# A change to a kernel

A Trainium2 kernel in Tile. Each change is traced through the code before it is run; then its result is given, and at the end why.

## The inputs

The reference program's inputs, by name, type and shape:

~~~text
x: float32 [1, 2048, 256]
ctx_1024: float32 [1, 1601, 256]
mask_Bx1xSxS2_bf0: bool [1, 1, 2048, 1601]
g_xattn: float32 [2]
g_ffn: float32 [2]
L0_xattn_wq_w: float32 [256, 256]
L0_xattn_wq_b: float32 [256]
L0_xattn_wk_w: float32 [256, 256]
L0_xattn_wk_b: float32 [256]
L0_xattn_wv_w: float32 [256, 256]
L0_xattn_wv_b: float32 [256]
L0_xattn_wo_w: float32 [256, 256]
L0_xattn_wo_b: float32 [256]
L0_xattn_ln_g: float32 [256]
L0_xattn_ln_b: float32 [256]
L0_ffn_w_gate: int32 [768, 256]
L0_ffn_w_up: int32 [768, 256]
L0_ffn_w_down: int32 [256, 768]
L1_xattn_Wq: float32 [256, 256]
L1_xattn_bq: float32 [256]
L1_xattn_Wk: float32 [256, 256]
L1_xattn_bk: float32 [256]
L1_xattn_Wv: float32 [256, 256]
L1_xattn_bv: float32 [256]
L1_xattn_Wo: float32 [256, 256]
L1_xattn_bo: float32 [256]
L1_ffn_gate_w: float32 [64, 256]
L1_ffn_gate_bias: float32 [64]
L1_ffn_Wg: float32 [64, 176, 256]
L1_ffn_Wu: float32 [64, 176, 256]
L1_ffn_Wd: float32 [64, 256, 176]
L1_ffn_Sg: float32 [352, 256]
L1_ffn_Su: float32 [352, 256]
L1_ffn_Sd: float32 [256, 352]
~~~

## The kernel

This version passes the check below. Parts that the changes do not touch are left out, as marked.

~~~python
from contextlib import ExitStack
import concourse.bass as bass
import concourse.tile as tile
from concourse import mybir
from concourse._compat import with_exitstack
F32 = mybir.dt.float32
I32 = mybir.dt.int32
U32 = mybir.dt.uint32
U8 = mybir.dt.uint8
AF = mybir.ActivationFunctionType
ALU = mybir.AluOpType
AX = mybir.AxisListType
PSUM = bass.MemoryType.PSUM
DRAM = bass.MemoryType.DRAM
P = 128
T = 2048
NK = 1601
D = 256
H = 16
HD = 16
TB = 512
NTB = T // TB
# ... lines 23 to 28 stand in the diff
E = 64
NG = 8
TOPG = 4
I = 176
SI = 2 * I
# ... lines 34 to 37 left out
SCH = [(0, P), (P, P), (2 * P, SI - 2 * P)]
# ... lines 39 to 44 left out
def bc(ap, axis, n):
    x = ap.unsqueeze(axis)
    shape = list(x.shape)
    shape[axis] = n
    return x.to_broadcast(shape)
@with_exitstack
def flamingo_kernel(ctx: ExitStack, tc: tile.TileContext, a: dict, out: bass.AP):
    nc = tc.nc
    cp = ctx.enter_context(tc.tile_pool(name="cp", bufs=1, side="left"))
    small = ctx.enter_context(tc.tile_pool(name="small", bufs=4, side="left"))
    dram = ctx.enter_context(tc.tile_pool(name="dram", bufs=1, space=DRAM))
    consts = cp.tile([P, C_ALL], F32, name="consts")
    rows = cp.tile([P, R_ALL], F32, name="rows")
    cols = cp.tile([P, 10], F32, name="cols")
    xres = cp.tile([P, T // P, D], F32, name="xres")
    pen = cp.tile([P, T // P], F32, name="pen")
    th = cp.tile([P, 4], F32, name="th")
    wgate = cp.tile([P, 2, E], F32, name="wgate")
    swg = cp.tile([P, 2, SI], F32, name="swg")
    swu = cp.tile([P, 2, SI], F32, name="swu")
    swd = cp.tile([P, len(SCH), D], F32, name="swd")
    ids = cp.tile([P, NJ, P], I32, name="ids")
    rws = cp.tile([P, NJ, P], F32, name="rws")
    tes = cp.tile([1, P], I32, name="tes")
    count = cp.tile([1, 1], I32, name="count")
    nc.sync.dma_start(consts, a["consts"])
    nc.sync.dma_start(cols, a["cols"])
    nc.scalar.dma_start(rows, a["rows"].partition_broadcast(P))
    ident = consts[:, C_ID : C_ID + P]
# ... lines 74 to 80 stand in the diff
    def blk(tb):
        return slice(4 * tb, 4 * tb + 4)
    def toks(tb):
        return slice(tb * TB, (tb + 1) * TB)
    def layernorm_pieces(src, dst, table=False):
        g = src.shape[1]
# ... lines 87 to 90 left out
        def spread(i0):
            for i in range(i0, i0 + 2):
                nc.vector.bn_stats(st[:, i, :], src[:, i, :])
                nc.vector.bn_aggr(mv[:, i, :], st[:, i, :])
        def apply():
# ... lines 96 to 99 left out
            if table:
                nc.scalar.activation(t, v, AF.Sqrt)
                nc.vector.reciprocal(y, t)
                steps = 1
            else:
                nc.vector.tensor_scalar(t.bitcast(I32), v.bitcast(I32), 1, None, ALU.logical_shift_right)
                nc.vector.tensor_scalar(y.bitcast(I32), t.bitcast(I32), -1.0, float(0x5F3759DF), ALU.mult, ALU.add)
                steps = 3
            nc.vector.tensor_scalar(v, v, -0.5, None, ALU.mult)
            for i in range(steps):
                nc.vector.tensor_mul(t, y, y)
                nc.vector.tensor_mul(t, t, v)
                nc.vector.scalar_tensor_tensor(rstd if i == steps - 1 else y, t, 1.5, y, ALU.add, ALU.mult)
            if table:
                for i in range(g):
                    nc.vector.tensor_scalar(
                        dst[:, i, :], src[:, i, :], mv[:, i, 0:1], rstd[:, i : i + 1], ALU.subtract, ALU.mult
                    )
            else:
                nc.vector.scalar_tensor_tensor(shift, mv[:, :, 0], -1.0, rstd, ALU.mult, ALU.mult)
        def write(i0):
            for i in range(i0, i0 + 2):
                nc.scalar.activation(
# ... lines 123 to 132 stand in the diff
        g = src.shape[1]
        for i in range(g):
            nc.tensor.transpose(ps[:, i * P : (i + 1) * P], src[:, i, k * P : (k + 1) * P], ident)
        if k == 0 and not both:
            nc.vector.tensor_copy(dst[:, k, :], ps[:, : g * P])
        else:
            nc.scalar.copy(dst[:, k, :], ps[:, : g * P])
    def transpose_block(src, dst, psum):
        for k in range(2):
            transpose_half(src, dst, psum, k)
    xtab = dram.tile([T + P, D], F32, name="xtab")
    lists = dram.tile([(E + 1) * T, 2], F32, name="lists")
    sums = [dram.tile([T + P, D], F32, name=f"sums{j}") for j in range(2)]
    ebase = cp.tile([P, E], F32, name="ebase")
# ... lines 147 to 157 left out
    def init_lists(init):
# ... lines 159 to 168 left out
        )
        nc.scalar.dma_start(xtab[T:, :], nothing)
        nc.scalar.dma_start(sums[0][T:, :], nothing)
        nc.scalar.dma_start(sums[1].rearrange("(n p) d -> p n d", p=P), bc(nothing, 1, T // P + 1))
# ... lines 173 to 179 stand in the diff
            sc = st["sc"] = tile_([E], "sc")
            nc.vector.tensor_scalar_add(sc, away, 1.0)
            nc.vector.reciprocal(sc, sc)
            choice = st["choice"] = tile_([E], "choice")
            nc.vector.scalar_tensor_tensor(choice, sc, -1e30, bc(row(R_GB, E), 1, g), ALU.max, ALU.add)
# ... lines 185 to 187 left out
        def best(i):
            for f in range(NG):
                nc.vector.max(st["top"][:, i, f, :], st["choice"][:, i, f * 8 : (f + 1) * 8])
        def groups():
# ... lines 192 to 194 left out
            ahead = st["ahead"] = tile_([NG, NG], "ahead")
            tie = tile_([NG, NG], "tie")
            other, own = bc(gs, 2, NG), bc(gs, 3, NG)
# ... lines 198 to 201 left out
        def mask():
# ... lines 203 to 208 left out
        def eight():
            masked = st["masked"]
            rest = tile_([E], "rest")
# ... lines 212 to 219 left out
        def before():
# ... lines 221 to 228 left out
        def places():
            place = st["place"]
            nc.vector.tensor_mul(place, place, taken[:, slice(n0, n0 + g), :])
            at = st["at"] = tile_([8], "at")
            for i in range(g):
                nc.vector.max(at[:, i, :], place[:, i, :])
            slot = st["slot"] = tile_([8], "slot", I32)
            nc.vector.tensor_scalar(slot, at, -1.0, None, ALU.add)
            pair = st["pair"] = tile_([8, 2], "pair")
# ... lines 238 to 244 left out
        def same():
            eq = st["same"] = tile_([8, E], "same")
            nc.vector.tensor_tensor(eq, bc(st["place"], 2, 8), bc(st["at"], 3, E), ALU.is_equal)
        def own():
            nc.vector.tensor_mul(st["same"], st["same"], bc(st["w"], 2, 8))
        def sort():
            w8 = st["w8"] = tile_([8], "w8")
            nc.vector.reduce_sum(w8, st["same"], axis=AX.X)
        def weights():
# ... lines 254 to 256 left out
            rec = tile_([], "rec8")
# ... lines 258 to 260 left out
            if not paced:
                nc.vector.tensor_mul(st["pair"][:, :, :, 1], st["w8"], bc(rec, 2, 8))
        def put(i, ks):
            for k in ks:
                if paced:
                    nc.scalar.activation(
                        st["pair"][:, i, k, 1:2], st["w8"][:, i, k : k + 1], AF.Copy, scale=st["rec"][:, i : i + 1]
                    )
                ins = nc.gpsimd.indirect_dma_start(
                    out=lists,
                    out_offset=bass.IndirectOffsetOnAxis(ap=st["slot"][:, i, k : k + 1].bitcast(U32), axis=0),
                    in_=st["pair"][:, i, k, :],
                    in_offset=None,
                )
# ... lines 275 to 291 stand in the diff
        return main + [(1, lambda i=i: put(i, range(8))) for i in range(g)], []
# ... lines 293 to 303 stand in the diff
        ) as psA:
            wq0 = wA.tile([P, 2, D], F32, name="wq0")
            wo0 = wA.tile([P, 2, D], F32, name="wo0")
            kvm = wA.tile([P, 2, P], F32, name="kvm")
# ... lines 308 to 310 left out
            def psum():
                return psA.tile([P, TB], F32, tag="ps", name="ps")
            with tc.tile_pool(name="kv", bufs=1, side="left") as kv, tc.tile_pool(
                name="psKV", bufs=1, space=PSUM
            ) as psKV:
                cT = kv.tile([P, 2, NK], F32, name="cT")
                wkv0 = kv.tile([P, 2, 2 * D], F32, name="wkv0")
                wk1 = kv.tile([P, 2, NQ * P], F32, name="wk1")
# ... lines 319 to 324 left out
                nc.sync.dma_start(wk1, a["wk1"].rearrange("(k p) o -> p k o", p=P))
                for tb in range(NTB):
                    nc.sync.dma_start(
                        xres[:, blk(tb), :], a["x"][toks(tb), :].rearrange("(n p) d -> p n d", p=P)
# ... lines 329 to 341 stand in the diff
                    nc.gpsimd.dma_start(
                        mk[:, :, :NK], a["mask"][toks(tb), :].rearrange("(n p) s -> p n s", p=P)
                    )
                    anym = small.tile([P, 4], F32, tag="anym")
                    nc.vector.tensor_reduce(anym, mk.bitcast(I32), axis=AX.X, op=ALU.max)
                    nc.vector.tensor_scalar(anym, anym, 0.0, SENTINEL, ALU.not_equal, ALU.mult)
                    nc.vector.tensor_scalar(pen[:, blk(tb)], anym, 1e10, None, ALU.mult)
                ktv = [psKV.tile([P, P], F32, name=f"ktv{h}") for h in range(2)]
                def ktv_step(t):
                    ks = KT[t][1]
                    for h in range(2):
                        nc.tensor.matmul(
                            ktv[h],
                            kv0[:ks, t, h * P : (h + 1) * P],
# ... lines 356 to 379 left out
                for h in range(2):
                    nc.vector.scalar_tensor_tensor(kvm[:, h, :], ktv[h], 0.25, blkmask, ALU.mult, ALU.mult)
                for q in range(NQ):
                    for k0, ks in KCH:
                        ps = psum()
                        for k in range(2):
                            nc.tensor.matmul(
                                ps[:, :ks],
                                wk1[:, k, q * P : (q + 1) * P],
                                cT[:, k, k0 : k0 + ks],
                                start=(k == 0),
                                stop=(k == 1),
                            )
# ... lines 393 to 398 stand in the diff
                    nc.vector.tensor_scalar(w, wi, 1.0 / 127.0, None, ALU.mult)
            with tc.tile_pool(name="bA", bufs=2, side="left") as bA:
                init_lists(bA)
                xn0 = [None] * NTB
                xnT0 = [None] * NTB
                def project(tb):
                    qT = bA.tile([P, 2, TB], F32, tag="qT", name="qT")
                    cxT = bA.tile([P, 2, TB], F32, tag="cxT", name="cxT")
                    for h in range(2):
                        ps = psum()
                        for k in range(2):
                            nc.tensor.matmul(
                                ps,
                                wq0[:, k, h * P : (h + 1) * P],
                                xnT0[tb][:, k, :],
                                start=(k == 0),
                                stop=(k == 1),
                            )
                        nc.scalar.activation(qT[:, h, :], ps, AF.Identity, bias=bq0[:, h : h + 1])
                    for h in range(2):
                        ps = psum()
                        nc.tensor.matmul(ps, kvm[:, h, :], qT[:, h, :], start=True, stop=True)
                        nc.scalar.copy(cxT[:, h, :], ps)
                    return cxT
# ... lines 423 to 446 left out
                def norm2(tb):
                    xn = bA.tile([P, 4, D], F32, tag="yA", name="xn2")
                    layernorm(xres[:, blk(tb), :], xn)
                    xnT = bA.tile([P, 2, TB], F32, tag="xnT", name="xnT2", bufs=3)
                    transpose_block(xn, xnT, psum)
                    return xnT
                def gate_up(xnT):
                    hT = []
                    for c in range(NHC):
                        pg, pu = psum(), psum()
# ... lines 457 to 467 left out
                def down(tb, hT):
                    for i in range(4):
                        ps = psum()
                        for c in range(NHC):
                            nc.tensor.matmul(
                                ps[:, :D],
                                hT[c][:, i * P : (i + 1) * P],
                                wd[:, c, :],
                                start=(c == 0),
                                stop=(c == NHC - 1),
                            )
                        n = 4 * tb + i
                        nc.vector.scalar_tensor_tensor(
                            xres[:, n, :], ps[:, :D], th[:, 1:2], xres[:, n, :], ALU.mult, ALU.add
                        )
# ... lines 483 to 485 left out
                    xnT0[tb] = bA.tile([P, 2, TB], F32, tag="xnT", name="xnT0", bufs=3)
# ... lines 487 to 491 left out
                for tb in range(NTB):
                    nxt = norm2(tb + 1) if tb + 1 < NTB else None
                    down(tb, gate_up(xnT2))
                    xnT2 = nxt
        cp2 = ctx.enter_context(tc.tile_pool(name="cp2", bufs=1, side="left"))
        xnT4 = cp2.tile([P, 2, T], F32, name="xnT4")
        with tc.tile_pool(name="bB", bufs=2, side="left") as bB, tc.tile_pool(
            name="psS", bufs=3, space=PSUM
        ) as psS, tc.tile_pool(name="psM", bufs=2, space=PSUM) as psM, tc.tile_pool(
            name="psV", bufs=1, space=PSUM
        ) as psV, tc.manual_schedule(engines={nc.tensor.engine, nc.vector.engine, nc.scalar.engine, nc.sync.engine}):
            def psm():
                return psS.tile([P, TB], F32, tag="pss", name="psm")
            def pair():
                return psM.tile([P, 2, TB], F32, tag="psm2", name="psm2")
# ... lines 507 to 530 stand in the diff
                    return t[:, q, :], lambda x: x
                return (
                    t[:, 2 * (q % 2) : 2 * (q % 2) + 2, part_of(u, 0)[1]],
                    lambda x: x.rearrange("p (h n) -> p h n", h=2),
                )
            class Max:
                def __init__(self, u, qT):
                    self.u, self.qT = u, qT
# ... lines 539 to 548 stand in the diff
                        KTa[r, q, k0 : k0 + ks],
                        start=True,
                        stop=True,
                    )
                def half(self, j0):
                    group = self.groups[0]
# ... lines 555 to 577 stand in the diff
                def alone(self):
                    for j0 in (0, 2):
                        job, reduce = self.half(j0)
                        job(j0)
                        job(j0 + 1)
                        reduce()
                def finish(self):
                    qm = bB.tile([P, TB], F32, tag="qm", name="qm")
                    def reduce():
                        nc.vector.reduce_max(
                            self.pad.rearrange("p i (j r) -> p i j r", r=32)[:, :, :, HD], self.part, axis=AX.X
                        )
                    def turn():
                        ps = psm()
                        for i in range(4):
# ... lines 593 to 599 stand in the diff
                    ps = psm()
                    for i in range(4):
                        nc.tensor.matmul(
                            ps[:, 4 * i : 4 * i + 4], av[:, i * P : (i + 1) * P], sel[:, 0:P:32], start=True, stop=True
                        )
                    nc.vector.reciprocal(rec, ps[:, :16].rearrange("p (i j) -> p i j", j=4))
                wide = bB.tile([P, 4, 4, 32], F32, tag="wide", name="wide", bufs=1)
                def widen():
                    nc.scalar.copy(wide, bc(rec, 3, 32))
                def scale():
                    ps = psm()
                    for i in range(4):
# ... lines 612 to 638 stand in the diff
                these = slice(n0 * P, (n0 + g) * P)
                def gate():
                    ps = psm()
                    for i in range(g):
                        n = n0 + i
                        for k in range(2):
                            nc.tensor.matmul(
                                ps[:, i * E : (i + 1) * E],
                                xnT4[:, k, n * P : (n + 1) * P],
                                wgate[:, k, :],
                                start=(k == 0),
                                stop=(k == 1),
                            )
                    nc.scalar.activation(
# ... lines 653 to 661 stand in the diff
                    (3, gate),
                ]
# ... lines 664 to 689 stand in the diff
                        )
                    def add():
                        nc.vector.scalar_tensor_tensor(
                            o[0][:, i, :], ps[:, :D], th[:, 3:4], xres[:, 4 * tb + i, :], ALU.mult, ALU.add
                        )
# ... lines 695 to 705 stand in the diff
                    cnt = bB.tile([P, E], F32, name="cnt", bufs=1)
                    nc.vector.tensor_sub(cnt, carry, ebase)
                    ps = psm()
                    nc.tensor.matmul(ps[:E, :P], cnt, ones, start=True, stop=True)
                    nt = st["nt"] = bB.tile([E, P], F32, name="nt", bufs=1)
                    nc.vector.tensor_scalar(nt, ps[:E, :P], 0.0, None, ALU.is_gt)
                    for j in range(1, T // S):
                        nc.vector.scalar_tensor_tensor(nt, ps[:E, :P], float(j * S * P), nt, ALU.is_gt, ALU.add)
                def experts():
                    notafter = bB.tile([E, E], F32, name="notafter", bufs=1)
                    nc.vector.tensor_add(notafter, earlier[:E, :E], ident[:E, :E])
                    ps = psm()
                    nc.tensor.matmul(ps[:, :E], st["nt"], notafter, start=True, stop=True)
                    upto = bB.tile([P, E], F32, name="upto", bufs=1)
                    nc.vector.tensor_copy(upto, ps[:, :E])
                    nc.vector.tensor_copy(count, upto[0:1, E - 1 : E])
                    done = bB.tile([P, E], F32, name="done", bufs=1)
                    nc.vector.tensor_scalar(done, upto, pidx, None, ALU.is_le)
                    te = st["te"] = bB.tile([P, 1], F32, name="te", bufs=1)
                    nc.vector.reduce_sum(te, done, axis=AX.X)
                    nc.vector.tensor_mul(done, done, upto)
                    first = bB.tile([P, 1], F32, name="first", bufs=1)
                    nc.vector.reduce_max(first, done, axis=AX.X)
                    at = bB.tile([P, 1], F32, name="at1", bufs=1)
                    nc.vector.tensor_sub(at, pidx, first)
                    nc.vector.scalar_tensor_tensor(at, te, float(T // S), at, ALU.mult, ALU.add)
                    ati = lists_at["ati"] = bB.tile([P, 1], I32, name="ati", bufs=1)
                    nc.vector.tensor_scalar(ati, at, float(E * T // S), None, ALU.min)
                    nc.vector.tensor_scalar(te, te, float(E - 1), None, ALU.min)
                def turn():
                    ps = psm()
                    nc.tensor.transpose(ps[:1, :P], st["te"], ident)
                    nc.vector.tensor_copy(tes, ps[:1, :P])
                return [(1, numbers), (1, experts), (1, turn)]
            lists_at = {}
            def read_lists():
# ... lines 742 to 749 left out
                def turn(j, c, dst):
                    ps = psm()
                    nc.tensor.transpose(ps[:, :P], gotv[:, j, :, c], ident)
                    nc.vector.tensor_copy(dst[:, j, :], ps[:, :P])
                return [
                    lambda j=j, c=c, dst=dst: turn(j, c, dst) for c, dst in ((0, ids), (1, rws)) for j in range(NJ)
                ]
# ... lines 757 to 773 stand in the diff
                ahead.alone()
            atTs = {}
            class Chain:
                def __init__(self):
                    self.pieces, self.since = [], -99
                def add(self, pieces):
# ... lines 780 to 805 stand in the diff
            def weighted(u, t, es, half):
                ks = KT[t][1]
                if t == 0 and half == 0:
                    pvs[u] = psV.tile([P, TB], F32, tag="pv", name="pv")
                cs = slice(half * TB // 2, (half + 1) * TB // 2)
                for j in range(4):
                    nc.tensor.matmul(
                        pvs[u][32 * j : 32 * j + 32, cs],
                        Va[:ks, t, 4 * part_of(u, half)[0] + j, :],
                        es[j][:ks, cs],
                        start=(t == 0 and half == 0),
                        stop=(t == NKT - 1 and half == 1),
                    )
# ... lines 819 to 825 stand in the diff
                    if tb < NTB - 1 and q == NQ - 1:
                        give(tb, range(4), True)
                    elif tb == NTB - 1 and q % 2 == 1:
                        give(tb, range(q - 1, q + 1), q < NQ - 1)
            def give(tb, tiles, paced):
                n0 = 4 * tb + tiles[0]
                away, rest = norm4(n0, len(tiles))
                rest = finish_block(tb, atTs[tb], tiles) + rest
                for i in range(0, len(tiles), 2):
                    main, later = route(n0 + i, 2, away[:, i : i + 2, :], bB, psm, paced)
                    rest += main + ([(1, lambda x=later: puts.add(x))] if later else [])
                norms.add([(0, lambda: giving.add(rest))])
# ... lines 838 to 847 stand in the diff
                tb, q = divmod(u, NQ)
                for t in range(NKT):
                    if t == 6 and q == 1 and tb + 1 < NTB:
                        asking.add(block_queries(tb + 1))
                    if ahead is not None and not ahead.groups:
                        qms[u + 1], last = ahead.finish()
                        maxima.add(last)
                        ahead = None
# ... lines 856 to 889 stand in the diff
                for _ in range(between.get(n, 0)):
                    step()
            assert not puts.pieces
            while steps or late is not None:
                step()
            for piece in read_lists():
                piece()
    wE = ctx.enter_context(tc.tile_pool(name="wE", bufs=6, side="right"))
    bE = ctx.enter_context(tc.tile_pool(name="bE", bufs=3, side="left"))
# ... lines 899 to 902 left out
    tiles = {}
# ... lines 904 to 911 left out
        for name, c0, i0, n in (("Wg", 0, 0, I), ("Wu", I, IA, I - IA), ("Wu", 2 * I - IA, 0, IA)):
# ... lines 913 to 930 left out
    def turn(t, xg):
        ps = fixed("pxt", t, 2, lambda n: psX.tile([P, 2, S], F32, tag="px", name=n))
# ... lines 933 to 938 left out
    def up(t, xT, wgu):
        pab = fixed("pab", t, 2, lambda n: psAB.tile([P, 2, S], F32, tag="pab", name=n))
        pc = fixed("pc", t, 2, lambda n: psC.tile([P, S], F32, tag="pc", name=n))
        for dst, c0, n in ((pab[:IA, 0, :], 0, IA), (pc, IA, P), (pab[:IA, 1, :], 2 * I - IA, IA)):
            for k in range(2):
                nc.tensor.matmul(dst, wgu[:, k, c0 : c0 + n], xT[:, k, :], start=(k == 0), stop=(k == 1))
        h = fixed("hE", t, 3, lambda n: bE.tile([P, 2, S], F32, name=n, bufs=1))
        s = fixed("sE", t, 3, lambda n: bE.tile([P, 2, S], F32, name=n, bufs=1))
        IC = I - IA
        nc.scalar.activation(s[:IA, 0, :], pab[:IA, 0, :], AF.Silu)
        nc.scalar.activation(s[:IC, 1, :], pc[:IC], AF.Silu)
        nc.vector.tensor_mul(h[:IA, 0, :], s[:IA, 0, :], pab[:IA, 1, :])
        nc.vector.tensor_mul(h[:IC, 1, :], s[:IC, 1, :], pc[IC:])
        return h
    def down(t, h, wd):
        py = fixed("py", t, 2, lambda n: psY.tile([P, NJ, D], F32, tag="py", name=n))
        for j in range(NJ):
            for c, n in enumerate((IA, I - IA)):
                nc.tensor.matmul(
                    py[:, j, :], h[:n, c, j * P : (j + 1) * P], wd[:n, c, :], start=(c == 0), stop=(c == 1)
                )
        y = fixed("yE", t, 3, lambda n: bE.tile([P, NJ, D], F32, name=n, bufs=1))
        for j in range(NJ):
            nc.vector.tensor_scalar(y[:, j, :], py[:, j, :], rws[:, j, t : t + 1], None, ALU.mult)
            nc.gpsimd.indirect_dma_start(
                out=sums[j],
                out_offset=bass.IndirectOffsetOnAxis(ap=ids[:, j, t : t + 1].bitcast(U32), axis=0),
                in_=y[:, j, :],
                in_offset=None,
                compute_op=ALU.add,
            )
    n = nc.values_load(count, min_val=0, max_val=NT)
    with tc.manual_schedule(), ExitStack() as ifs:
        ws, xgs, xTs, hs = {}, {}, {}, {}
# ... lines 973 to 984 left out
    parts = [bE.tile([P, 2, 4, D], F32, tag="oF", name="oF", bufs=NTB) for _ in range(NTB)]
    with tc.manual_schedule(engines={nc.vector.engine, nc.scalar.engine, nc.sync.engine}):
        for tb in range(NTB):
# ... lines 988 to 991 left out
        for tb in range(NTB):
# ... lines 993 to 996 left out
def _layouts(x):
# ... lines 998 to 1033 left out
    cols = np.concatenate(
# ... lines 1035 to 1041 left out
    wo1 = np.zeros((H, 32, D), f)
# ... lines 1043 to 1086 left out
~~~

## The check

Each version is built for the chip and then run in the instruction-level simulator with its race detector on. The run must end, and the outputs must be finite and agree with the reference within bounds. A version can fail by a data race, a semaphore race, a deadlock, NaN or inf, wrong values, a read of memory that it has not written, or a refusal by the build. The simulator fills memory that was never written with NaN and refuses most reads of bytes that still belong to an earlier tile. Tile gives a tile its slot at its first write; tiles of one tag take their slots in the order in which the code first writes them, while other ready work may be reordered; a deadlock over slots is found when the kernel is built.

## Change 1, to the kernel above

~~~diff
--- before.py
+++ after.py
@@ -23,6 +23,7 @@
 NQ = 4
 KT = [(i * P, min(P, NK - i * P)) for i in range((NK + P - 1) // P)]
 NKT = len(KT)
+TAIL = NK - 3 * TB
 KCH = [(0, 512), (512, 512), (1024, 512), (1536, NK - 1536)]
 HID = 768
 NHC = HID // P
@@ -74,7 +75,8 @@
     blkmask = consts[:, C_BLK : C_BLK + P]
     sel = consts[:, C_SEL : C_SEL + P]
     tri = consts[:, C_TRI : C_TRI + NG * NG].rearrange("p (g f) -> p g f", f=NG)
-    bq0, bqp, bkp = cols[:, 0:2], cols[:, 2:6], cols[:, 6:10]
+    bq0, bkp = cols[:, 0:2], cols[:, 6:10]
+    bq1 = cp.tile([P, 2], F32, name="bq1")
     nc.scalar.activation(th, rows[:, R_G : R_G + 4], AF.Tanh)
     def row(start, n=D):
         return rows[:, start : start + n]
@@ -123,10 +125,10 @@
                     dst[:, i, :], src[:, i, :], AF.Identity, bias=shift[:, i : i + 1], scale=rstd[:, i : i + 1]
                 )
         pairs = range(0, g, 2)
-        pieces = [*[(1, lambda i=i: spread(i)) for i in pairs], (1, apply)]
+        pieces = [*[(1, lambda i=i: spread(i), 1.2) for i in pairs], (1, apply, 1.9)]
         return pieces if table else [*pieces, *[(1 if i else 2, lambda i=i: write(i)) for i in pairs]]
     def layernorm(src, dst):
-        for _, piece in layernorm_pieces(src, dst, True):
+        for _, piece, *_ in layernorm_pieces(src, dst, True):
             piece()
     def transpose_half(src, dst, psum, k, both=False):
         ps = psum()
@@ -173,7 +175,7 @@
     def route(n0, g, away, pool, psum, paced):
         def tile_(shape, name, dtype=F32):
             return pool.tile(
-                [P, g, *shape], dtype, tag=name, name=name, bufs=2 if name in ("slot", "pair", "w8", "rec8") else 1
+                [P, g, *shape], dtype, tag=name, name=name, bufs=3 if name in ("slot", "pair", "w8", "rec8") else 1
             )
         st = {}
         def choose():
@@ -275,17 +277,17 @@
                 tc.declare_no_dep(ins.ins, group="put", reason="slots are distinct")
                 tc.add_to_no_dep_group("put", ins.ins)
         main = [
-            (2, choose),
-            *[(1, lambda i=i: best(i)) for i in range(g)],
-            (1, groups),
-            (1, mask),
-            (1, eight),
-            (2, before),
-            (1, places),
-            (1, same),
-            (2, own),
-            (2, sort),
-            (2, weights),
+            (2, choose, 1.6),
+            *[(1, lambda i=i: best(i), 0.7) for i in range(g)],
+            (1, groups, 1.4),
+            (1, mask, 1.0),
+            (1, eight, 1.6),
+            (2, before, 0.9),
+            (1, places, 0.5),
+            (1, same, 1.2),
+            (2, own, 1.2),
+            (2, sort, 1.2),
+            (2, weights, 0.6),
         ]
         if paced:
             return main, [(2, lambda i=i, k=k: put(i, [k])) for i in range(g) for k in range(8)]
@@ -293,11 +295,12 @@
     with tc.tile_pool(name="att", bufs=1, side="right") as att:
         KTa = att.tile([P, NQ, NK], F32, name="KTa")
         Va = att.tile([P, NKT, H, 32], F32, name="Va")
-        wq1 = att.tile([P, 2, NQ * P], F32, name="wq1")
-        wo1 = att.tile([P, NQ, D], F32, name="wo1")
+        wq1 = att.tile([P, 2, D], F32, name="wq1")
+        wo1 = att.tile([P, 2, D], F32, name="wo1")
+        KTt = att.tile([P, NQ, 2 * TAIL], F32, name="KTt")
         maxpad = [att.tile([P, 4, P], F32, name=f"maxpad{i}") for i in range(2)]
         nc.gpsimd.memset(Va, 1.0)
-        for m in maxpad:
+        for m in [*maxpad, KTt]:
             nc.gpsimd.memset(m, 0.0)
         with tc.tile_pool(name="wA", bufs=1, side="left") as wA, tc.tile_pool(
             name="psA", bufs=6, space=PSUM
@@ -329,13 +332,23 @@
                     )
                 nc.sync.dma_start(wq0, a["wq0"].rearrange("(k p) o -> p k o", p=P))
                 nc.sync.dma_start(wo0, a["wo0"].rearrange("(k p) o -> p k o", p=P))
-                nc.sync.dma_start(wq1, a["wq1"].rearrange("(k p) o -> p k o", p=P))
-                nc.sync.dma_start(wo1, a["wo1"].rearrange("(q p) o -> p q o", p=P))
                 nc.sync.dma_start(wgate, a["wgate"].rearrange("(k p) o -> p k o", p=P))
                 nc.sync.dma_start(swg, a["Sg"].rearrange("(k p) i -> p k i", p=P))
                 nc.sync.dma_start(swu, a["Su"].rearrange("(k p) i -> p k i", p=P))
                 for c, (i0, n) in enumerate(SCH):
                     nc.sync.dma_start(swd[:n, c, :], a["Sd"][i0 : i0 + n, :])
+                for k in range(2):
+                    nc.sync.dma_start(
+                        wq1[:, k, :].rearrange("p (h r) -> p h r", r=HD),
+                        a["wq1"][k * P : (k + 1) * P, :].rearrange("p (h r) -> p h r", r=32)[:, :, :HD],
+                    )
+                for n in range(P // HD):
+                    nc.sync.dma_start(
+                        bq1[n * HD : (n + 1) * HD, :], a["cols"][n % 4 * 32 : n % 4 * 32 + HD, 2 + n // 4 : 6 : 2]
+                    )
+                for h in range(H):
+                    k, n = divmod(h, P // HD)
+                    nc.sync.dma_start(wo1[n * HD : (n + 1) * HD, k, :], a["wo1"][32 * h : 32 * h + HD, :])
                 for tb in range(NTB):
                     mk = kv.tile([P, 4, 1604], U8, tag="mk", name="mk", bufs=1)
                     nc.gpsimd.memset(mk[:, :, NK:1604], 0)
@@ -393,6 +406,9 @@
                         nc.scalar.activation(
                             KTa[:, q, k0 : k0 + ks], ps[:, :ks], AF.Identity, bias=bkp[:, q : q + 1]
                         )
+                for j in range(4):
+                    r = slice(32 * j, 32 * j + 32)
+                    nc.scalar.copy(KTt[r, :, j % 2 * TAIL : (j % 2 + 1) * TAIL], KTa[r, :, 3 * TB :])
                 for name, w, n in (("wg", wg, HID), ("wu", wu, HID), ("wd", wd, D)):
                     wi = kv.tile(list(w.shape), I32, tag="wi", name="wi", bufs=1)
                     nc.scalar.dma_start(wi, a[name].rearrange("(k p) o -> p k o", p=P))
@@ -507,24 +523,32 @@
             def queries(tb, qT):
                 xn = bB.tile([P, 4, D], F32, tag="xnB", name="xnB")
                 xnT = bB.tile([P, 2, TB], F32, tag="xnTB", name="xnTB", bufs=1)
-                def project(q):
+                qc = bB.tile([P, 2, TB], F32, tag="qc", name="qc", bufs=1)
+                def project(c):
                     ps = psm()
                     for k in range(2):
                         nc.tensor.matmul(
-                            ps, wq1[:, k, q * P : (q + 1) * P], xnT[:, k, :], start=(k == 0), stop=(k == 1)
-                        )
-                    nc.scalar.activation(qT[:, q, :], ps, AF.Identity, bias=bqp[:, q : q + 1])
+                            ps, wq1[:, k, c * P : (c + 1) * P], xnT[:, k, :], start=(k == 0), stop=(k == 1)
+                        )
+                    nc.scalar.activation(qc[:, c, :], ps, AF.Identity, bias=bq1[:, c : c + 1])
+                    for n in range(P // HD):
+                        q, j = divmod(c * P // HD + n, 4)
+                        nc.sync.dma_start(qT[32 * j : 32 * j + HD, q, :], qc[n * HD : (n + 1) * HD, c, :])
                 return [
                     *layernorm_pieces(xres[:, blk(tb), :], xn),
                     (2, lambda: transpose_half(xn, xnT, psm, 0, True)),
                     (2, lambda: transpose_half(xn, xnT, psm, 1, True)),
-                    *[(3 if q == 0 else 2, lambda q=q: project(q)) for q in range(NQ)],
+                    *[(3 if c == 0 else 2, lambda c=c: project(c)) for c in range(2)],
                 ]
             def part_of(u, half):
                 tb, q = divmod(u, NQ)
                 if tb < NTB - 1:
                     return q, slice(half * TB // 2, (half + 1) * TB // 2)
                 return 2 * (q % 2) + half, slice(q // 2 * TB // 2, (q // 2 + 1) * TB // 2)
+            def parts(u):
+                if u // NQ < NTB - 1:
+                    return [(u % NQ, slice(0, TB), slice(0, TB))]
+                return [(*part_of(u, h), slice(h * TB // 2, (h + 1) * TB // 2)) for h in range(2)]
             def of_unit(u, t):
                 tb, q = divmod(u, NQ)
                 if tb < NTB - 1:
@@ -539,10 +563,12 @@
                     self.pad = maxpad[u % 2]
                     self.part = bB.tile([P, 4, 4, 4], F32, tag="part", name="part")
                     self.groups = [(i, c) for i in range(4) for c in range(3)] + [None]
+                def at(self, i):
+                    q, cs = part_of(self.u, i // 2)
+                    return q, cs.start + i % 2 * P
                 def mm(self, out, i, j, k0, ks):
                     r = slice(32 * j, 32 * j + 32)
-                    q, cs = part_of(self.u, i // 2)
-                    n0 = cs.start + i % 2 * P
+                    q, n0 = self.at(i)
                     nc.tensor.matmul(
                         out,
                         self.qT[r, q, n0 : n0 + P],
@@ -555,23 +581,30 @@
                     if j0 == 2:
                         self.groups.pop(0)
                     ps = pair()
-                    n = NK - 3 * TB
                     heads = slice(j0, j0 + 2)
                     def job(j):
                         if group is not None:
                             i, c = group
                             self.mm(ps[:, j - j0, :], i, j, c * TB, TB)
-                        else:
-                            for i in range(4):
-                                self.mm(ps[:, j - j0, i * n : (i + 1) * n], i, j, 3 * TB, n)
+                            return
+                        r = slice(32 * j0, 32 * j0 + 64)
+                        for i in range(2):
+                            q, n0 = self.at(2 * (j - j0) + i)
+                            nc.tensor.matmul(
+                                ps[:, j - j0, i * 2 * TAIL : (i + 1) * 2 * TAIL],
+                                self.qT[r, q, n0 : n0 + P],
+                                KTt[r, q, :],
+                                start=True,
+                                stop=True,
+                            )
                     def reduce():
                         if group is not None:
                             i, c = group
                             nc.vector.reduce_max(self.part[:, i, heads, c], ps, axis=AX.X)
                         else:
                             nc.vector.reduce_max(
-                                self.part[:, :, heads, 3].rearrange("p i j -> p j i"),
-                                ps[:, :, : 4 * n].rearrange("p j (i k) -> p j i k", k=n),
+                                self.part[:, :, heads, 3].rearrange("p (b i) j -> p b i j", b=2),
+                                ps[:, :, : 4 * TAIL].rearrange("p b (i j k) -> p b i j k", i=2, j=2),
                                 axis=AX.X,
                             )
                     return job, reduce
@@ -593,7 +626,7 @@
                             nc.tensor.transpose(ps[:, i * P : (i + 1) * P], self.pad[:, i, :], ident)
                         mine, like = of_unit(self.u, self.qT)
                         nc.vector.tensor_add(like(qm), mine, like(ps))
-                    return qm, [(1, reduce), (2, turn)]
+                    return qm, [(1, reduce, 0.2), (2, turn, 0.7)]
             def normalise(u, av, atT):
                 rec = bB.tile([P, 4, 4], F32, tag="rec", name="rec")
                 def sums():
@@ -612,27 +645,28 @@
                         nc.tensor.transpose(
                             ps[:, i * P : (i + 1) * P], wide[:, i].rearrange("p j r -> p (j r)"), ident
                         )
-                    mine, like = of_unit(u, atT)
-                    nc.vector.tensor_mul(mine, like(av), like(ps))
-                return [(2, sums), (2, widen), (2, scale)]
+                    nc.vector.tensor_mul(av, av, ps)
+                    for q, of_block, mine in parts(u):
+                        for j in range(4):
+                            c, n = divmod(4 * q + j, P // HD)
+                            nc.sync.dma_start(
+                                atT[n * HD : (n + 1) * HD, c, of_block], av[32 * j : 32 * j + HD, mine]
+                            )
+                return [(2, sums, 0.3), (2, widen), (2, scale, 0.7)]
             def finish_block(tb, atT, tiles):
                 n0 = 4 * tb + tiles[0]
                 t = bB.tile([P, len(tiles), D], F32, tag="xnB", name="tB")
                 def project(i):
                     ps = psm()
-                    for q in range(NQ):
+                    for k in range(2):
                         nc.tensor.matmul(
-                            ps[:, :D],
-                            atT[:, q, i * P : (i + 1) * P],
-                            wo1[:, q, :],
-                            start=(q == 0),
-                            stop=(q == NQ - 1),
+                            ps[:, :D], atT[:, k, i * P : (i + 1) * P], wo1[:, k, :], start=(k == 0), stop=(k == 1)
                         )
                     nc.vector.tensor_add(t[:, i - tiles[0], :], ps[:, :D], row(R_BO1))
                     if i == tiles[-1]:
                         mine = xres[:, n0 : n0 + len(tiles), :]
                         nc.vector.scalar_tensor_tensor(mine, t, th[:, 2:3], mine, ALU.mult, ALU.add)
-                return [(3 if i == tiles[0] else 2, lambda i=i: project(i)) for i in tiles]
+                return [(3 if i == tiles[0] else 2, lambda i=i: project(i), 0.4) for i in tiles]
             def norm4(n0, g):
                 xn = bB.tile([P, g, D], F32, tag="xnB", name="xn4")
                 away = bB.tile([P, g, E], F32, tag="away", name="away", bufs=1)
@@ -653,9 +687,9 @@
                         away, ps[:, : g * E].rearrange("p (i e) -> p i e", e=E), AF.Exp, scale=-1.0
                     )
                     nc.sync.dma_start(xtab[these, :].rearrange("(n p) d -> p n d", p=P), xn)
-                (_, first), *rest = layernorm_pieces(xres[:, n0 : n0 + g, :], xn)
+                (_, *first), *rest = layernorm_pieces(xres[:, n0 : n0 + g, :], xn)
                 return away, [
-                    (2, first),
+                    (2, *first),
                     *rest,
                     (2, lambda: transpose_half(xn, xnT4[:, :, these], psm, 0, True)),
                     (2, lambda: transpose_half(xn, xnT4[:, :, these], psm, 1, True)),
@@ -664,26 +698,26 @@
             def shared(tb, hs):
                 o = []
                 def up(c, i0, n):
-                    ps = pair()
-                    for j, w in enumerate((swg, swu)):
+                    pg, pu = psm(), psm()
+                    for w, ps in ((swg, pg), (swu, pu)):
                         for k in range(2):
                             nc.tensor.matmul(
-                                ps[:n, j, :], w[:, k, i0 : i0 + n], xnT4[:, k, toks(tb)], start=(k == 0), stop=(k == 1)
+                                ps[:n], w[:, k, i0 : i0 + n], xnT4[:, k, toks(tb)], start=(k == 0), stop=(k == 1)
                             )
-                    h = hs[:n, c, :]
-                    nc.scalar.activation(h, ps[:n, 0, :], AF.Tanh, scale=0.5)
+                    h = hs[c][:n]
+                    nc.scalar.activation(h, pg[:n], AF.Tanh, scale=0.5)
                     def product():
-                        nc.vector.scalar_tensor_tensor(h, h, 1.0, ps[:n, 0, :], ALU.add, ALU.mult)
-                        nc.vector.scalar_tensor_tensor(h, h, 0.5, ps[:n, 1, :], ALU.mult, ALU.mult)
+                        nc.vector.scalar_tensor_tensor(h, h, 1.0, pg[:n], ALU.add, ALU.mult)
+                        nc.vector.scalar_tensor_tensor(h, h, 0.5, pu[:n], ALU.mult, ALU.mult)
                     return product
                 def down(i):
                     if i == 0:
                         o.append(bB.tile([P, 4, D], F32, tag="xnB", name="oS"))
-                    ps = pair()[:, 0, :]
+                    ps = psm()
                     for c, (i0, n) in enumerate(SCH):
                         nc.tensor.matmul(
                             ps[:, :D],
-                            hs[:n, c, i * P : (i + 1) * P],
+                            hs[c][:n, i * P : (i + 1) * P],
                             swd[:n, c, :],
                             start=(c == 0),
                             stop=(c == len(SCH) - 1),
@@ -695,11 +729,10 @@
                         if i == 3:
                             nc.sync.dma_start(sums[0][toks(tb), :].rearrange("(n p) d -> p n d", p=P), o[0])
                     return add
-                return [
-                    *[lambda c=c, i0=i0, n=n: up(c, i0, n) for c, (i0, n) in enumerate(SCH)],
-                    lambda: None,
-                    *[lambda i=i: down(i) for i in range(4)],
-                ]
+                return (
+                    [lambda c=c, i0=i0, n=n: up(c, i0, n) for c, (i0, n) in enumerate(SCH)],
+                    [lambda i=i: down(i) for i in range(4)],
+                )
             def tile_table():
                 st = {}
                 def numbers():
@@ -757,17 +790,20 @@
             NU = NTB * NQ
             LEAD = 2
             qTs = {}
+            qTw = [bB.tile([P, NQ, TB], F32, name=f"qTw{i}", bufs=1) for i in range(2)]
+            for w in qTw:
+                nc.gpsimd.memset(w, 0.0)
             def block_queries(tb):
-                qTs[tb] = bB.tile([P, NQ, TB], F32, tag="qTB", name="qTB")
+                qTs[tb] = qTw[tb % 2]
                 return queries(tb, qTs[tb])
             qms = {}
-            for _, piece in block_queries(0):
+            for _, piece, *_ in block_queries(0):
                 piece()
             first = Max(0, qTs[0])
             while first.groups:
                 first.alone()
             qms[0], last = first.finish()
-            for _, piece in last:
+            for _, piece, *_ in last:
                 piece()
             ahead = Max(1, qTs[0])
             for _ in range(LEAD):
@@ -780,26 +816,35 @@
                     if not self.pieces:
                         self.since = slot
                     self.pieces += pieces
-                def pop(self):
-                    if not self.pieces or slot < self.since + self.pieces[0][0]:
+                def pop(self, most=99):
+                    nonlocal debt
+                    if not self.pieces or slot < self.since + min(most, self.pieces[0][0]):
+                        return False
+                    if debt > 1.5 and self is not maxima:
                         return False
                     self.since = slot
-                    self.pieces.pop(0)[1]()
+                    _, piece, *work = self.pieces.pop(0)
+                    piece()
+                    debt += sum(work)
                     return True
             slot = 0
+            debt = 0.0
             maxima, norms, asking, giving, puts = [Chain() for _ in range(5)]
             def small_stage(u):
-                nonlocal slot
-                slot += 1 if u < NU - 1 else 2
-                any(chain.pop() for chain in (maxima, norms, asking, giving))
-                puts.pop()
-            def score(u, t, j, es):
+                nonlocal slot, debt
+                for _ in range(1 if u < NU - 1 else 2):
+                    slot += 1
+                    debt = max(0.0, debt - (0.6 if u < NU - 1 else 1.2))
+                    any(chain.pop() for chain in (maxima, norms, asking, giving))
+                    puts.pop(2 if u < NU - 1 else 1)
+            def score(u, t, j, es, ps):
                 k0, ks = KT[t]
                 r = slice(32 * j, 32 * j + 32)
-                ps = psm()
-                (q0, _), (q1, _) = [part_of(u, half) for half in range(2)]
-                for q, cs in [(q0, slice(0, TB))] if q0 == q1 else [(q0, slice(0, TB // 2)), (q1, slice(TB // 2, TB))]:
+                for q, _, cs in parts(u):
                     nc.tensor.matmul(ps[:ks, cs], KTa[r, q, k0 : k0 + ks], qms[u][r, cs], start=True, stop=True)
+                return lambda: expo(t, j, es, ps)
+            def expo(t, j, es, ps):
+                ks = KT[t][1]
                 es[j] = bB.tile([P, TB], F32, tag="es", name="es", bufs=9)
                 nc.scalar.activation(es[j][:ks], ps[:ks], AF.Exp, scale=0.25)
             pvs = {}
@@ -819,7 +864,7 @@
                 if t == NKT - 1 and half == 1:
                     tb, q = divmod(u, NQ)
                     if q == 0:
-                        atTs[tb] = bB.tile([P, NQ, TB], F32, tag="atT", name="atT", bufs=1)
+                        atTs[tb] = bB.tile([P, 2, TB], F32, tag="atT", name="atT", bufs=1)
                     av = bB.tile([P, TB], F32, tag="av", name="av")
                     nc.scalar.copy(av, pvs.pop(u))
                     norms.add(normalise(u, av, atTs[tb]))
@@ -838,10 +883,9 @@
             late = None
             def step():
                 nonlocal late
-                rest = steps.pop(0)() if steps else None
                 if late is not None:
                     late()
-                late = rest
+                late = steps.pop(0)() if steps else None
             steps = []
             before = None
             for u in range(NU):
@@ -856,34 +900,53 @@
                         if u + 2 < NU:
                             assert not asking.pieces or (u + 2) % NQ
                             ahead = Max(u + 2, qTs[(u + 2) // NQ])
-                    if u == NU - 1 and t == 0:
-                        hs = bB.tile([P, NQ, TB], F32, tag="qTB", name="hS")
-                        steps += [step for b in range(NTB - 1) for step in shared(b, hs)]
                     es = {}
+                    if u == NU - 1:
+                        if t == 0:
+                            hS = qTw[NTB % 2]
+                            hT = bB.tile([P, 2, TB], F32, tag="xnTB", name="hT", bufs=1)
+                            hQ = bB.tile([P, TB], F32, tag="qm", name="hQ")
+                            hs = [[hS[:, 0, :], hS[:, 1, :], hS[:, 2, :]], [hT[:, 0, :], hT[:, 1, :], hQ]] * 2
+                            downs = []
+                            for b in range(NTB - 1):
+                                ups, last = shared(b, hs[b])
+                                for i, up in enumerate(ups):
+                                    steps += [up, *downs[i : i + 1 if i < 2 else 4]]
+                                downs = last
+                            steps += downs
+                        banks = [pair(), pair()]
+                        rest = [score(u, t, j, es, banks[i // 2][:, i % 2, :]) for i, j in enumerate((3, 2, 0, 1))]
+                        for piece in rest:
+                            piece()
+                        for half in range(2):
+                            weighted(*before, half)
+                            small_stage(u)
+                            step()
+                        before = (u, t, es)
+                        continue
                     for half, (sa, sb) in enumerate(((3, 2), (0, 1))):
-                        job = None
-                        if ahead is not None:
-                            job, reduce = ahead.half(2 * half)
-                        score(u, t, sa, es)
+                        job, reduce = ahead.half(2 * half) if ahead is not None else (None, None)
+                        score(u, t, sa, es, psm())()
                         if job is not None:
                             job(2 * half + 1)
                             job(2 * half)
                             reduce()
-                        score(u, t, sb, es)
+                        score(u, t, sb, es, psm())()
                         if before is not None:
                             weighted(*before, half)
                         small_stage(u)
-                        step()
                     before = (u, t, es)
                 assert not maxima.pieces
             for half in range(2):
                 weighted(*before, half)
             assert not asking.pieces
-            steps += shared(NTB - 1, hs)
+            assert not steps
+            ups, last = shared(NTB - 1, hs[NTB - 1])
+            steps += ups + last
             between = {20: 1, 24: 2, 25: 1, 26: 1}
             norms.pieces.pop()[1]()
             assert len(giving.pieces) == 22 and len(norms.pieces) == 3
-            for n, (_, piece) in enumerate(norms.pieces + giving.pieces + tile_table()):
+            for n, (_, piece, *_) in enumerate(norms.pieces + giving.pieces + tile_table()):
                 piece()
                 if puts.pieces:
                     puts.pieces.pop(0)[1]()
~~~

### Trace

1. Hunks in order.
- `TAIL = NK - 3 * TB` = 65.
- `bqp` goes; new tile `bq1` [P, 2].
- Pieces gain a third element, a cost; unpackings gain `*_`.
- `route`: tags slot, pair, w8, rec8 go to `bufs=3`.
- `wq1`, `wo1` shrink to [P, 2, D]; new `KTt` [P, 4, 130], zeroed.
- New packing DMAs for `wq1`, `bq1`, `wo1`.
- `KTt` is filled from the tail of `KTa`.
- `queries`: two projections into `qc`, then DMAs into `qT`.
- New `parts`, `Max.at`; tail maxima use 64-row matmuls.
- `normalise` scales `av` in place and DMAs into a packed `atT`; `finish_block` contracts over 2 chunks.
- `shared` uses `psm()` instead of `pair()` and a list `hs`.
- `qTw` replaces tag "qTB"; `debt` throttles the chains; `step` is reordered; the last unit scores into `pair()` banks.

2. The DMA into `bq1`. The source is `a["cols"][n % 4 * 32 : n % 4 * 32 + HD, 2 + n // 4 : 6 : 2]`. For n = 0 it is rows 0:16, columns 2 and 4; for n = 5 rows 32:48, columns 3 and 5; for n = 7 rows 96:112, columns 3 and 5. Packed chunk c, slot n is head 8c + n, whose padded place is q = 2c + n//4, j = n%4, column 2 + q. The values therefore match. Is the operand legal? The last dim has step 2 and count 2, so each run is one 4-byte element. The Trainium skill, DMA: Bandwidth & Descriptors, states that a strided last dim lowers to one descriptor per element and advises rearranging so that it is contiguous. That is 32 descriptors per DMA, far below the 65,535 limit. The hardware runs it; whether the builder accepts it the Trainium skill does not say. This stays open as a possible refusal.

3. `wq1` and `wo1`. The source columns are viewed as h = 16, r = 32 and cut to `:HD`; the destination is h = 16, r = 16, with 64-byte runs. For `wo1`, h = 0 gives k = 0, rows 0:16; h = 9 gives k = 1, rows 16:32 from source rows 288:304; h = 15 gives k = 1, rows 112:128. All 128 × 2 rows are written, and the head order equals that of `divmod(4 * q + j, P // HD)` in `scale`.

4. `qT` through `qc`. With c = 1, n = 3 the head is 11, q = 2, j = 3, rows 96:112. Only rows 32j:32j+16 are written. Who writes rows 32j+16:32j+32? The line `nc.gpsimd.memset(w, 0.0)` on both `qTw` tiles, once. The old activation wrote weight padding plus `bqp` there; the host layout is left out. Row 32j+16 of `qm` receives the maximum from `pad[..., HD]` added onto zero, as intended.

5. Reuse of `qTw`. Block tb+1 writes `qTw[(tb+1) % 2]`, last read for block tb−1, whose maxima and `turn` are issued before unit (tb, 1). Block 3 uses `qTw[1]`. `hS = qTw[NTB % 2]` = `qTw[0]`, held by block 2, last read by the `turn` for unit 11 during unit 10. Its padding is overwritten at unit 15 with no later query read.

6. Does `debt` delay `asking` past `assert not asking.pieces or (u + 2) % NQ`? A `Max` has 13 groups and one goes per t. `Max(1)` starts with 11 left, so it ends at u = 0, t = 11, and every later one ends at t = 11 too. Queries are added at q = 1, t = 6 and needed at q = 2, t = 11: 18 trips, 36 slots. The delays are 1+1+1+2+1+2+2+3+2 = 15 slots, with costs 4.3. Competing pieces cost 0.9 (maxima) and 1.0 (norms) per unit. Debt drains 0.6 a slot, 21.6 over the window, so the chain empties in time.

7. Tail maxima. `KTt[r, :, j % 2 * TAIL : ...]` places head j at rows 32j:32j+32, columns 0:65 for even j and 65:130 for odd j; the rest is zero. For j0 = 0, rows 0:64 of `qT` against `KTt[0:64]` give head 0 in columns 0:65 and head 1 in 65:130. Bank b = j − j0 holds token tiles 2b and 2b+1 in 260 columns. The reduce reads `p b (i j k)` with 2·2·65 = 260 and writes `part[:, (b i), heads, 3]`. Both banks come from the same 64-row tile, at start partition 0 or 64, so no two row tiles share a bank. Each matmul has `start=True`, which clears bits only, and nothing accumulates.

8. `scale`. `nc.vector.tensor_mul(av, av, ps)` has one PSUM input. For u = 13 (q = 1), `parts` yields heads-group 2 with tokens 0:256 from `av[:, 0:256]` and group 3 from `av[:, 256:512]`. Units 12 and 13 fill all four groups for tokens 0:256, which `give(tb, range(0, 2))` reads; units 14 and 15 fill 256:512. Every row of `atT[:, k, :]` is written before `project`.

9. The last unit's steps. For b = 0 the list is up0, up1, up2. For b = 1 it is up0, d0, up1, d1, up2, d2, d3; b = 2 is alike; four downs follow. The total is 3+7+7+4 = 21 over 26 calls of `step()`, so the last `late` runs at call 22 and `assert not steps` holds. Block 2 writes `hs[2]` = `hS` after block 0's downs are issued. Block 3 writes `hT`/`hQ` after block 1's downs. `late()` now runs before the next step, so `product` precedes d0 and the removed `lambda: None` is not needed.

10. PSUM slots in unit 15. `psS` has 3 banks. `up` holds `pg` and `pu` until `product`, one step later. Between them `small_stage` runs two pieces, each taking at most one `psm()` whose reader is issued in the same piece. The first takes the third bank; the second needs a freed bank. Slots come from a free pool, and the first piece's bank frees on its own reader, so no wait reaches `product`. Scores use both `pair()` slots, released by Exp before the next t.

11. Tags of `hT` and `hQ`. "xnTB" with `bufs=1` was last used by block 3's queries, finished in unit 10. Tag "qm" has two slots: `qms[15]` is live and `qms[14]` ends with the scores of unit 14, so `hQ` gets that slot. Tag "xnB" has two slots shared by `oS`, `tB` and `xn4`; `oS` lives four steps. For block 3, `give` at unit 13 adds `tB` then `xn4`, each released within its own chain, leaving a slot for `oS`.

12. The tail. `norms.pop` needs 3 pieces after dropping the last, so unit 14's norms must drain in unit 15: 52 slots at 1.2 drain, ample. `between` supplies 5 steps and the `while` loop finishes the rest. `assert not puts.pieces` depends on `puts.pop(1)` once per call, 26 calls in unit 15, against up to 32 queued puts; the drain in the final loop adds 28 more pops.

13. Space. `wq1` and `wo1` save 4 KiB, `atT` 4 KiB; `qc` adds 4 KiB, `KTt` 2080 bytes, route tags little. `qTw` equals the old "qTB". Growth is not positive.

14. Weighing. No race, unwritten read or wrong index follows from the printed lines. The open items are the strided source of `bq1` (step 2), the trace-time asserts under `debt`, and slot order in unit 15. The riskiest new access is the read of `qT` padding rows, closed by `nc.gpsimd.memset(w, 0.0)`. The strided DMA is legal on the chip with correct values, and a refusal would rest on builder behaviour that is not shown. The forecast is a pass, with a refusal at build as the next most likely result.

Verdict before the run: it passes the check (chance of passing: 57 in 100).

### Result

The version passed the check. It also gave the right result on a Trainium2 chip.

## Why change 1 passed

A near version deadlocked:

~~~text
DeadlockException: Deadlock detected!
Tile pair_9499 (needed by I-9500, InstIota from kernel.py::240) is waiting for a slot of tag 'pair' (without tag= or offset=, a tile's tag is its name) of pool 'bB' (bufs=2); all of that tag's slots are held by pair_7436, pair_8923.
Tile slot_9497 (needed by I-9498, InstTensorScalarPtr from kernel.py::238) is waiting for a slot of tag 'slot' (without tag= or offset=, a tile's tag is its name) of pool 'bB' (bufs=2); all of that tag's slots are held by slot_7434, slot_8921.
If the tiles on a line above must be live at the same time, raise bufs= for their tag or give some of them another tag.
  line 1146, in kernel: with _tile.TileContext(nc) as tc:
~~~

From that version to this one:

~~~diff
--- before.py
+++ after.py
@@ -176,5 +176,5 @@
         def tile_(shape, name, dtype=F32):
             return pool.tile(
-                [P, g, *shape], dtype, tag=name, name=name, bufs=2 if name in ("slot", "pair", "w8", "rec8") else 1
+                [P, g, *shape], dtype, tag=name, name=name, bufs=3 if name in ("slot", "pair", "w8", "rec8") else 1
             )
         st = {}
~~~

The tightest place is the rotation of `slot` and `pair` in `route`. Both are first written in `places` and stay live until the 16 `put` pieces of a paced route have run.

In the earlier kernel `puts.pop()` issued one put every two slots whatever else ran, and `bufs=2` sufficed. The change adds `if debt > 1.5 and self is not maxima: return False`, which also blocks `puts`. One block's `giving` pieces add 31.1 of debt (4 × 0.4, 4.3, 2 × 12.6) against a drain of 0.6 a slot, so puts can fall behind; no run shown isolates `debt` as the reason.

The rule comes from the message: a tile waits at its first write while all slots of its tag are held. With `bufs=2`, `slot_9497` and `pair_9499` wait on `slot_7434`, `slot_8921`, `pair_7436` and `pair_8923`, so three routes are live. The message names neither the routes nor the rest of the cycle. Likely the oldest route's remaining puts, each beginning with a ScalarE Copy into `pair`, are traced after the waiting `places`. Under `tc.manual_schedule` they then likely stand behind ScalarE work that needs the blocked VectorE.

The line `bufs=3 if name in ("slot", "pair", "w8", "rec8")` gives the third route a slot. Whether `w8` and `rec8` need it was not run.

The trace in hindsight. The pass was forecast without the deciding line: step 1 lists `bufs=3` and step 13 counts only its space. Step 14 names the `qT` padding as riskiest, though `slot` and `pair` were tighter.

Step 12 is false: "`puts.pop(1)` once per call, 26 calls". It stands inside the two-trip loop, giving 52 attempts, each gated by `debt`. Its "up to 32 queued puts" was a guess.

Step 6 leaves out the 31.1 of debt per block from `giving`. Step 11 is false in "`oS` lives four steps": for blocks 0 and 1 the downs are interleaved with up1 and up2 of the next block, so `oS` lives six steps. Step 4 rested on the left-out host layout, step 10 partly on the left-out body of `before`.

The result settles the open doubts: the strided `bq1` DMA builds and is right on the chip, the asserts hold, and unit 15's slots do not cycle.

To carry over. When a change throttles the chain that issues a tile's last readers under a manual schedule, count how many tiles of that tag are live when the next one is first written. Compare that count with the tag's `bufs`.
